# A change to a kernel

A Trainium2 kernel in raw Bass. Each change is traced through the code before it is run; then its result is given, and at the end why.

## The inputs

From the reference program:

~~~python
kernel_name = 'mk_cond_resid_d4_seqx_r4_804f51'
~~~

The reference program's inputs, by name, type and shape:

~~~text
x: float32 [128, 64, 1024]
itok_B_0_15: int32 [128]
itok_B_78_3631: int32 [128]
itok_B_1_7: int32 [128]
itok_B_8_3872: int32 [128]
L0_cond_weights: float32 [16, 64, 64]
L1_cond_log_dt: float32 [64]
L1_cond_C: float32 [64, 64, 2]
L1_cond_log_A_real: float32 [64, 64]
L1_cond_A_imag: float32 [64, 64]
L1_cond_D: float32 [64]
L2_cond_weight: float32 [1024, 1024]
L2_cond_bias: float32 [1024]
L2_cond_lora_a_weights: float32 [8, 16, 1024]
L2_cond_lora_b_weights: float32 [8, 1024, 16]
L2_cond_scaling_factors: float32 [8]
L3_cond_log_dt: float32 [64]
L3_cond_C: float32 [64, 64, 2]
L3_cond_log_A_real: float32 [64, 64]
L3_cond_A_imag: float32 [64, 64]
L3_cond_D: float32 [64]
~~~

## The kernel

This version passes the check below. Parts that the changes do not touch are left out, as marked.

~~~python
import math
from contextlib import ExitStack
import concourse.bass as bass
from concourse import mybir
ALU = mybir.AluOpType
ACT = mybir.ActivationFunctionType
F32 = mybir.dt.float32
F16 = mybir.dt.float16
I32 = mybir.dt.int32
U8 = mybir.dt.uint8
P = 128
B, C, T = 128, 64, 1024
NBLK = T // P
NID, NADAPT, RANK = 16, 8, 16
NMODE = 64
XS, WS = 32.0, 64.0
FS = XS * WS
PAIRS = B // 2
NXIN = 4
GPAIRS = 8
STEPS = PAIRS // GPAIRS
NPART = 4
HG = 4
NG = C // HG
COLS = HG * B
TB = 32
CH = 2 * C // NBLK
KROW = P + T
ROUND = 12582912.0
TWO_PI_HI = 6.28125
TWO_PI_LO = 2 * math.pi - TWO_PI_HI
LN2_HI = 0.693359375
LN2_LO = math.log(2.0) - LN2_HI
PI_CLAMP = 3.1415925
TURN = 6.2831845
def at_least(engine, semaphore, value):
    if not (isinstance(value, int) and value <= 0):
        engine.wait_ge(semaphore, value)
def build(nc, x, ids0, len1, ids2, len3, w0, ssm1, ssm3, w2, bias2, lora_a, lora_b, lora_s, out):
    with ExitStack() as ctx:
        def sem(name):
            return ctx.enter_context(nc.semaphore(name))
        def sb(name, shape, dt):
            return ctx.enter_context(nc.sbuf_tensor(name, shape, dt))
        x1_dram = nc.dram_tensor("x1_scratch", [NBLK, P, C, B], F32).ap()
        krow_t = nc.dram_tensor("krow_scratch", [2, C, 2, KROW], F16)
        krow = krow_t.ap()
        ps = ctx.enter_context(nc.psum_tensor("ps", [P, 8, 512], F32))
# ... lines 49 to 58 left out
        def part_of(tile, at_kb, kb, dt=F32):
            v = tile[:, int(at_kb * 256):int((at_kb + kb) * 256)]
            return v if dt == F32 else v.bitcast(dt)
# ... lines 62 to 65 left out
        angle_r, angle_l, turn_r, turn_own, turn_oth = [part_of(gbuf, 16 + 2 * n, 2) for n in range(5)]
# ... lines 67 to 73 left out
        steps = sb("steps", [P, 2 * TB], F32)
        d_row = sb("d_row", [1, 2 * C], F32)
        arena = sb("arena", [P, 120 * 256], F32)
        def area(at_kb, kb, dt=F32):
            return part_of(arena, at_kb, kb, dt)
# ... lines 79 to 107 left out
        pcol = small[:, 0:1]
        phase_own = small[:, 1:2]
        phase_oth = small[:, 2:3]
        quarter_own = small[:, 3:4]
        quarter_oth = small[:, 4:5]
# ... lines 113 to 127 left out
        table_step = sem("table_step")
        masks_ready = sem("masks_ready")
        params_ready = sem("params_ready")
        params_turned = sem("params_turned")
        turned_copied = sem("turned_copied")
        angles_ready = sem("angles_ready")
        sines_ready = sem("sines_ready")
        table_angles = sem("table_angles")
        table_sines = sem("table_sines")
        tables_ready = sem("tables_ready")
        k_summed = sem("k_summed")
        k_scaled = sem("k_scaled")
        k_hi = sem("k_hi")
        k_split = sem("k_split")
        krow_stored = sem("krow_stored")
        zeros_ready = sem("zeros_ready")
        w0_ready = sem("w0_ready")
        w0_hi = sem("w0_hi")
        w0_lo = sem("w0_lo")
        pick_cleared = sem("pick_cleared")
        pick_summed = sem("pick_summed")
        pick_hi_copied = sem("pick_hi_copied")
        pick_lo_copied = sem("pick_lo_copied")
        x_loaded = [sem(f"x_loaded{s}") for s in range(4)]
        x_hi = sem("x_hi")
# ... lines 153 to 159 left out
        w2_rev = sem("w2_rev")
        w2_ready = sem("w2_ready")
        w2_turned = sem("w2_turned")
        w2_hi = sem("w2_hi")
        w2_lo = sem("w2_lo")
        x1_loaded = [sem(f"x1_loaded{h}") for h in range(HG)]
        g1_loaded = [sem(f"g1_loaded{h}") for h in range(HG)]
# ... lines 167 to 187 left out
        LOT_B, LOT_A, LOT_W = 0, 1, 2
        x_pairs = x.rearrange("(n q) c t -> (q c) n t", q=2)
        def lot_target(n, part):
            if isinstance(n, int) and n == LOT_B:
                return bt[:, part, :].rearrange("p (m o) -> p m o", m=NBLK)
            if isinstance(n, int) and n == LOT_A:
                return at[:, part, :, :]
            return w2t[:, part, :, bass.ds((n - LOT_W) * P, P)]
        def turned_tiles(n):
            tiles = ps[:, 6:8, :].rearrange("p q (m o) -> p (q m) o", m=4)
            return tiles if isinstance(n, int) and n == LOT_A else tiles[:, :, ::-1]
        def half_cols(tile, half):
            return tile[0:NID, :].rearrange("i (c d) -> i c d", d=C)[:, :, half * (C // 2):(half + 1) * (C // 2)]
        def wide(tile):
            return tile.rearrange("p (h l) -> p h l", h=CH)
        block = ctx.enter_context(nc.Block())
        @block.sync
        def _(sp):
# ... lines 206 to 211 left out
            def load_x(i, m):
                k, g = m // STEPS, m % STEPS
                n = 2 * STEPS * i + m
                at_least(sp, x_hi, n - 3)
                at_least(sp, x_lo, n - 3)
                t0 = (2 * i + k) * P
                sp.dma_start(xin[:, m % 4], x_pairs[:, g * GPAIRS:(g + 1) * GPAIRS, bass.ds(t0, P)]).then_inc(x_loaded[m % 4], 16)
            def store_x1(i, k, part):
                sp.wait_ge(s0_left_out, (2 * i + k + 1) * STEPS)
                sp.wait_ge(s0_right_out, (2 * i + k + 1) * STEPS)
                d0, d1 = max(HG, part * (C // NPART)), (part + 1) * (C // NPART)
                sp.dma_start(x1_dram[bass.ds(2 * i + k, 1), :, d0:d1, :].rearrange("o p d b -> (o p) (d b)"),
                             xq[:, k, d0:d1].rearrange("p d b -> p (d b)")).then_inc(x1_stored[k][part], 16)
            STORE_AT = {3: 0, 4: 1, 6: 2, 7: 3}
            def stage0(i, first):
                for m in range(2 * STEPS):
                    k, step = m // STEPS, m % STEPS
                    load_x(i, m)
                    if step in STORE_AT and not (first and k == 0):
                        store_x1(*((i, 0) if k else (i - 1, 1)), STORE_AT[step])
# ... lines 232 to 234 left out
            def load_g(v, g, h):
                tile = (g1n[:, h % 2], g3[:, h])[v]
                src = bass.AP(krow_t, (HG * g + h) * (2 * KROW) + v * (C * 2 * KROW) + 1, [[1, P], [KROW, 2], [1, T]])
                sp.dma_start(tile, src).then_inc((g1_loaded, g3_loaded)[v][h], 16)
            def load_x1(g, h):
                src = x1_dram.rearrange("k p d b -> p d k b")[:, bass.ds(HG * g + h, 1)].rearrange("p o k b -> p (o k) b")
                sp.dma_start(x1f[:, h], src).then_inc(x1_loaded[h], 16)
            def load_g1(g, h):
                at_least(sp, g1_turned, HG * g + h - 1)
                load_g(0, g, h)
            sp.wait_ge(krow_stored, 16 + 32)
            sp.wait_ge(w2_lo, LOT_W + NBLK)
            for h in range(2):
                load_g1(0, h)
# ... lines 249 to 259 left out
            def reload_first(g, h):
                load_g1(g, h)
                sp.wait_ge(x2_hi, HG * (g - 1) + h + 1)
                sp.wait_ge(x2_lo, HG * (g - 1) + h + 1)
                load_x1(g, h)
            for h in range(HG):
                reload_first(1, h)
            def body(g, more1, more2):
                if more2:
                    for h in range(HG):
                        reload_first(g + 2, h)
                for h in range(HG):
                    sp.wait_ge(c3_past, HG * g + h + 1)
                    sp.dma_start(out[:, bass.ds(HG * g + h, 1), :].rearrange("b o t -> b (o t)"), outt[:, h]).then_inc(out_stored[h], 16)
                    if more1:
                        sp.wait_ge(c3_summed, HG * g + h + 1)
                        load_g(1, g + 1, h)
# ... lines 277 to 297 left out
            def split_lo(i, m):
                pool.wait_ge(x_hi, 2 * STEPS * i + m + 1)
                nc.gpsimd.tensor_tensor(xl[:, m % 2, :, ::-1], xin[:, m % 4], xh[:, m % 2, :, ::-1],
                                        ALU.subtract).then_inc(x_lo, 1)
# ... lines 302 to 307 left out
        def _(pe):
            for n in range(16):
                dgroup, part = n // 2, n % 2
                if n % 8 == 0:
                    pe.wait_ge(w0_hi, n // 8 + 1)
                    pe.wait_ge(w0_lo, n // 8 + 1)
                at_least(pe, (pick_hi_copied, pick_lo_copied)[part], dgroup - 3)
                src = (w0h, w0l)[part][0:NID, :].rearrange("i (c d) -> i d c", d=C)
                for e in range(8):
                    for q in range(2):
                        mm = nc.tensor.matmul(ps[q * C:(q + 1) * C, n % 8, e * PAIRS:(e + 1) * PAIRS], src[:, 8 * dgroup + e, :],
                                              onehot[:, :].rearrange("i (n q) -> i q n", q=2)[:, q, :], start=True, stop=True)
                mm.then_inc(pick_summed, 1)
            pe.wait_ge(pick_hi_copied, 8)
            pe.wait_ge(pick_lo_copied, 8)
            def turn_params():
                pe.wait_ge(params_ready, 1)
                nc.tensor.transpose(ps[:, 5, 0:NBLK], bias_rev[0:NBLK, :], ident[0:NBLK, 0:NBLK])
                for n in range(4):
                    mm = nc.tensor.transpose(ps[:, 4, n * P:(n + 1) * P], prm[:, 1024 + n * P:1024 + (n + 1) * P], ident[:, :])
                mm.then_inc(params_turned, 1)
            def sum_k(c):
                pe.wait_ge(tables_ready, c + 1)
                if isinstance(c, int) and c == 0:
                    pe.wait_ge(turned_copied, 1)
                at_least(pe, k_scaled, c)
                for h in range(CH):
                    mm = nc.tensor.matmul(ps[0:TB, 4, h * TB:(h + 1) * TB], turn_own[:, h * TB:(h + 1) * TB],
                                          turn_r[:, h * TB:(h + 1) * TB], start=True, stop=True)
                mm.then_inc(k_summed, 1)
            def turn_lot(n):
                pe.wait_ge(w2_ready, n + 1)
                at_least(pe, w2_hi, n)
                at_least(pe, w2_lo, n)
                for m in range(NBLK):
                    mm = nc.tensor.transpose(ps[:, 6 + m // 4, (m % 4) * P:(m % 4 + 1) * P], wrow_rev[:, m * P:(m + 1) * P],
                                             ident[:, :])
                mm.then_inc(w2_turned, 1)
            def stage0(i, first):
                for m in range(2 * STEPS):
                    n = 2 * STEPS * i + m
                    s = m % 2
                    k, step = m // STEPS, m % STEPS
                    blk = 2 * i + k
                    pe.wait_ge(x_hi, n + 1)
                    pe.wait_ge(x_lo, n + 1)
                    at_least(pe, s0_left_out, n - 1)
                    at_least(pe, s0_right_out, n - 1)
                    for j in range(GPAIRS):
                        o = ps[:, 2 * s + j // 4, (j % 4) * P:(j % 4 + 1) * P]
                        w = pick[:, step * GPAIRS + j]
                        nc.tensor.matmul(o, xh[:, s, j, :], w[:, 0, :], start=True, stop=False)
                        nc.tensor.matmul(o, xh[:, s, j, :], w[:, 1, :], start=False, stop=False)
                        mm = nc.tensor.matmul(o, xl[:, s, j, :], w[:, 0, :], start=False, stop=True)
                    mm.then_inc(s0_summed, 1)
                    if first and k == 0:
                        if step == 0:
                            turn_lot(LOT_B)
                        if step == 3:
                            turn_lot(LOT_A)
                        if step == 5:
                            turn_lot(LOT_W)
                    elif step == 4:
                        turn_lot(blk + LOT_W)
                    if step == 6:
                        sum_k(blk)
            pe.wait_ge(iota_done, 7)
            turn_params()
            stage0(0, True)
            with pe.Fori(1, NBLK // 2) as i:
                stage0(i, False)
            pe.wait_ge(s0_left_out, NBLK * STEPS)
            pe.wait_ge(s0_right_out, NBLK * STEPS)
            pe.wait_ge(k_scaled, NBLK)
            pe.wait_ge(w2_hi, LOT_W + NBLK)
            pe.wait_ge(w2_lo, LOT_W + NBLK)
            def conv1(g, h):
                n = HG * g + h
                b0 = 2 * (h % 2)
                pe.wait_ge(g1_turned, n + 1)
                pe.wait_ge(x1_hi, n + 1)
                pe.wait_ge(x1_lo, n + 1)
                if h < 2:
                    at_least(pe, c3_out, HG * (g - 1))
                else:
                    pe.wait_ge(c1_out, n - 1)
                products = [(0, x1h), (0, x1l), (1, x1h)]
                for d in range(NBLK):
                    for q, (part, xx) in enumerate(products):
                        w = g1[:, h, part, d * P:(d + 1) * P]
                        first, last = d == 0 and q == 0, q == 2
                        if d < 4:
                            nc.tensor.matmul(ps[:, b0, d * B:4 * B], w, xx[:, h, 0:4 - d, :],
                                             start=first, stop=(d == 3 and last))
                        lo = max(0, 4 - d)
                        mm = nc.tensor.matmul(ps[:, b0 + 1, (lo + d - 4) * B:4 * B], w, xx[:, h, lo:NBLK - d, :],
                                              start=first, stop=(d == NBLK - 1 and last))
                mm.then_inc(c1_summed, 1)
            def stage2(g):
                pe.wait_ge(x2_hi, HG * (g + 1))
                pe.wait_ge(x2_lo, HG * (g + 1))
                at_least(pe, c3_past, HG * g)
                products = [(0, x2h), (0, x2l), (1, x2h)]
                for k in range(NBLK):
                    for q, (part, xx) in enumerate(products):
                        mm = nc.tensor.matmul(ps[:, 7, :], at[:, part, k, :], xx[:, :, k, :],
                                              start=(k == 0 and q == 0), stop=(k == NBLK - 1 and q == 2))
                mm.then_inc(low_summed, 1)
                for o in range(NBLK):
                    if o >= 3:
                        pe.wait_ge(s2_out, NBLK * g + o - 2)
                    for k in range(NBLK):
                        for q, (part, xx) in enumerate(products):
                            nc.tensor.matmul(ps[:, 4 + o % 3, :], w2t[:, part, k, o * P:(o + 1) * P], xx[:, :, k, :],
                                             start=(k == 0 and q == 0), stop=False)
                    if o == 0:
                        pe.wait_ge(low_hi, g + 1)
                        pe.wait_ge(low_lo, g + 1)
                    for q, (part, xx) in enumerate([(0, lowh), (0, lowl), (1, lowh)]):
                        mm = nc.tensor.matmul(ps[:, 4 + o % 3, :], bt[:, part, o * P:(o + 1) * P], xx, start=False, stop=(q == 2))
                    mm.then_inc(s2_summed, 1)
            def conv3(g, h):
                n = HG * g + h
# ... lines 431 to 435 left out
                if h < 2:
                    pe.wait_ge(c1_out, conv1_sums_read(g, h))
                else:
                    pe.wait_ge(c3_out, n - 1)
                    pe.wait_ge(c3_past, n - 1)
                for j in range(NBLK):
                    for xx, parts in ((x3h, (0, 1)), (x3l, (0,))):
# ... lines 443 to 452 left out
                        mm = nc.tensor.matmul(ps[:, t0 + j // 4, (j % 4) * P:(j % 4 + 1) * P], w, flip[:, :],
                                              start=(xx is x3h), stop=(xx is x3l))
                mm.then_inc(c3_summed, 1)
            def conv1_sums_read(g, h):
                if isinstance(g, int) and g == NG - 1:
                    return HG * NG
                return HG * (g + 1) + 3 + h
            for h in range(HG):
                conv1(0, h)
            def body(g, more1):
                stage2(g)
                if more1:
                    for h in range(HG):
                        conv1(g + 1, h)
                for h in range(HG):
                    conv3(g, h)
# ... lines 469 to 474 left out
        def _(act):
            def load_lot(n):
                at_least(act, w2_ready, n)
                if isinstance(n, int) and n == LOT_B:
                    for a in range(NADAPT):
                        act.dma_start(wrow.rearrange("p (k a r) -> p k a r", k=NBLK, a=NADAPT)[:, :, a, :],
                                      lora_b[a].rearrange("(k o) r -> o k r", k=NBLK)).then_inc(wrow_loaded, 16)
                elif isinstance(n, int) and n == LOT_A:
                    act.dma_start(wrow, lora_a.rearrange("a r i -> (a r) i")).then_inc(wrow_loaded, 16)
                else:
                    act.dma_start(wrow, w2[bass.ds((n - LOT_W) * P, P), :]).then_inc(wrow_loaded, 16)
            def store_k(c):
                act.wait_ge(k_split, c + 1)
                rows = krow.rearrange("v h s n -> (v h) s n")[bass.ds(c * CH, CH)]
                for part, half in enumerate((kh, kl)):
                    act.dma_start(rows[:, part, P:].rearrange("h (a b) -> a h b", a=TB),
                                  half[0:TB, :].rearrange("a (h b) -> a h b", h=CH)).then_inc(krow_stored, 16)
            for v in range(2):
                rows = slice(v * C, (v + 1) * C)
# ... lines 494 to 507 left out
            act.wait_ge(angles_ready, 1)
            nc.scalar.activation(prm[:, 640:832], prm[:, 640:832], ACT.Sin).then_inc(sines_ready, 1)
            nc.scalar.activation(prm[:, 832:896], prm[:, 512:576], ACT.Tanh, scale=0.5).then_inc(sines_ready, 1)
            act.wait_ge(w0_ready, 1)
            for half in range(2):
                nc.scalar.activation(half_cols(w0h, half), half_cols(w0n, half), ACT.Copy, scale=FS).then_inc(w0_hi, 1)
            act.wait_ge(pick_cleared, 1)
            for dgroup in range(8):
                act.wait_ge(pick_summed, 2 * dgroup + 1)
                for q in range(2):
                    rows = slice(q * C, (q + 1) * C)
                    e = nc.scalar.activation(pick[rows, :, 0, q * C + 8 * dgroup:q * C + 8 * dgroup + 8],
                                             ps[rows, 2 * dgroup % 8, :].rearrange("p (e n) -> p n e", e=8), ACT.Copy)
                e.then_inc(pick_hi_copied, 1)
            def copy_turned():
                act.wait_ge(params_turned, 1)
                nc.scalar.activation(turned.rearrange("p n r -> p (n r)"), ps[:, 4, :], ACT.Copy).then_inc(turned_copied, 1)
            def chunk_sines(c):
                act.wait_ge(table_angles, c + 1)
                nc.scalar.activation(turn_r, turn_r, ACT.Sin, bias=phase_own, scale=-TURN)
                nc.scalar.activation(turn_own, turn_own, ACT.Sin, bias=phase_own, scale=-TURN)
                nc.scalar.activation(turn_oth, turn_oth, ACT.Sin, bias=phase_oth, scale=-TURN)
                nc.scalar.activation(angle_r, angle_r, ACT.Exp)
                nc.scalar.activation(angle_l, angle_l, ACT.Exp).then_inc(table_sines, 1)
            def scale_k(c):
                act.wait_ge(k_summed, c + 1)
                nc.scalar.activation(kf[0:TB, :], ps[0:TB, 4, :], ACT.Copy, scale=WS).then_inc(k_scaled, 1)
            def lot_hi(n):
                act.wait_ge(w2_turned, n + 1)
                nc.scalar.activation(act_gate, pcol, ACT.Copy)
                nc.scalar.activation(lot_target(n, 0), turned_tiles(n), ACT.Copy,
                                     scale=WS).then_inc(w2_hi, 1)
            def split_hi(i, m):
                n = 2 * STEPS * i + m
                act.wait_ge(x_loaded[m % 4], 4 * 16 * i + 16 * (m // 4 + 1))
                at_least(act, s0_summed, n - 1)
                nc.scalar.activation(xh[:, m % 2, :, ::-1], xin[:, m % 4], ACT.Copy).then_inc(x_hi, 1)
            def copy_left(i, m):
                k, g = m // STEPS, m % STEPS
                if g == 0:
                    for part in range(NPART):
                        at_least(act, x1_stored[k][part], 16 * i)
                    at_least(act, x1_kept, 2 * i + k - 1)
                act.wait_ge(s0_summed, 2 * STEPS * i + m + 1)
                nc.scalar.activation(xq[:, k, :, 16 * g:16 * g + 8], ps[:, 2 * (m % 2), :].rearrange("p (b d) -> p d b", d=C),
                                     ACT.Copy).then_inc(s0_left_out, 1)
            def stage0(i, first):
                for m in range(2 * STEPS):
                    k, step = m // STEPS, m % STEPS
                    blk = 2 * i + k
                    split_hi(i, m)
                    if m:
                        copy_left(i, m - 1)
                    if first and k == 0:
                        if step == 0:
                            copy_turned()
                        if step == 1:
                            load_lot(LOT_A)
                            lot_hi(LOT_B)
                        if step == 3:
                            load_lot(LOT_W)
                        if step == 4:
                            lot_hi(LOT_A)
                        if step == 6:
                            lot_hi(LOT_W)
                    else:
                        if step == 0:
                            load_lot(blk + LOT_W)
                        if step == 2:
                            store_k(blk - 1)
                        if step == 5:
                            lot_hi(blk + LOT_W)
                    if step == 3:
                        chunk_sines(blk)
                    if step == 7:
                        scale_k(blk)
                copy_left(i, 2 * STEPS - 1)
            stage0(0, True)
            with act.Fori(1, NBLK // 2) as i:
                stage0(i, False)
            store_k(NBLK - 1)
            def x1_split_hi(g, h):
                if isinstance(g, int) and g == 0:
                    act.wait_ge(x1_kept, NBLK)
                else:
                    act.wait_ge(x1_loaded[h], 16 * g)
                nc.scalar.activation(x1h[:, h], x1f[:, h], ACT.Copy, scale=XS / FS).then_inc(x1_hi, 1)
            def x2_split_hi(g, h):
                act.wait_ge(c1_out, HG * g + h + 1)
                nc.scalar.activation(x2h[:, h], x1f[:, h], ACT.Copy, scale=XS / FS).then_inc(x2_hi, 1)
            for h in range(HG):
                x1_split_hi(0, h)
            for h in range(HG):
# ... lines 601 to 603 left out
            def body(g, more1, more2):
                act.wait_ge(low_scaled, g + 1)
                nc.scalar.activation(lowh.rearrange("p (h b) -> p h b", h=HG), lowf, ACT.Copy).then_inc(low_hi, 1)
                for o in range(NBLK):
                    act.wait_ge(s2_summed, NBLK * g + o + 1)
                    nc.scalar.activation(x3h[:, :, o, :], ps[:, 4 + o % 3, :].rearrange("p (h b) -> p h b", h=HG), ACT.Identity,
                                         bias=biasx[:, o:o + 1], scale=XS / FS).then_inc(x3_hi, 1)
                if more1:
                    for h in range(HG):
                        x2_split_hi(g + 1, h)
                for h in range(HG):
                    act.wait_ge(c3_summed, HG * g + h + 1)
                    at_least(act, out_stored[h], 16 * g)
                    nc.scalar.activation(outt[:, h].rearrange("p (n c) -> p n c", n=2), ps[:, 2 * (h % 2):2 * (h % 2) + 2, :],
                                         ACT.Copy, scale=1.0 / FS).then_inc(c3_out, 1)
                    if more2:
                        x1_split_hi(g + 2, h)
# ... lines 621 to 626 left out
        def _(dve):
            step = [0]
            def link(ins):
                step[0] += 1
                ins.then_inc(dve_step, 1)
                dve.wait_ge(dve_step, step[0])
# ... lines 633 to 646 left out
            def col(n, w=64):
                return prm[:, 64 * n:64 * n + w]
            def exp_exact(dst, src, w, t1, t2, t3):
                link(ts(t1, src, 1.0 / math.log(2.0), ROUND, ALU.mult, ALU.add))
                link(ts(t1, t1, ROUND, None, ALU.subtract))
                link(stt(t2, t1, -LN2_HI, src, ALU.mult, ALU.add))
                link(stt(t2, t1, -LN2_LO, t2, ALU.mult, ALU.add))
                link(ts(t3, t2, 1.0 / 5040, None, ALU.mult))
                for c in (720, 120, 24, 6, 2, 1):
                    link(stt(t3, t3, 1.0 / c, t2, ALU.add, ALU.mult))
                link(ts(t3, t3, 1.0, None, ALU.add))
                link(ts(t1.bitcast(I32), t1, 127.0, 8388608.0, ALU.add, ALU.mult))
                link(tt(dst, t3, t1, ALU.mult))
            def turns(dst, src, tmp, quarter, phase):
                link(ts(tmp, src, 1.0 / (2 * math.pi), quarter, ALU.mult, ALU.add))
                link(ts(tmp, tmp, ROUND, ROUND, ALU.add, ALU.subtract))
                link(stt(dst, tmp, -TWO_PI_HI, src, ALU.mult, ALU.add))
                link(stt(dst, tmp, -TWO_PI_LO, dst, ALU.mult, ALU.add))
                link(ts(dst, dst, phase, PI_CLAMP, ALU.add, ALU.min))
                link(ts(dst, dst, -PI_CLAMP, None, ALU.max))
# ... lines 667 to 683 left out
            link(tt(t[4], ai, ai, ALU.mult))
            link(tt(t[4], t[4], t[5], ALU.add))
            link(nc.vector.reciprocal(t[7], t[4]))
            dve.wait_ge(w0_loaded, 64)
            diag = w0n[0:NID, 0:C * C]
            diag = bass.AP(diag.tensor, diag.offset, [diag.ap[0], [C + 1, C]])
            ts(diag, diag, 1.0, None, ALU.add).then_inc(w0_ready, 1)
            link(ts(rank_adapter, pcol, 1.0 / RANK, -0.5 + 0.5 / RANK, ALU.mult, ALU.add))
            link(ts(rank_adapter, rank_adapter, ROUND, ROUND, ALU.add, ALU.subtract))
            dve.wait_ge(consts_loaded, 16 * (NADAPT + 1))
            link(ts(rank_scale, rank_scale, XS / FS, None, ALU.mult))
            ts(adapter_scale[:, :], idf[:, 2, :], rank_adapter, rank_scale, ALU.is_equal, ALU.mult)
            nc.vector.tensor_copy(bias_rev[0:NBLK, ::-1], biasn[0:NBLK, :])
            link(ts(quarter_own, pcol, float(C), 0.25, ALU.is_lt, ALU.mult))
            link(ts(quarter_oth, quarter_own, -1.0, 0.25, ALU.mult, ALU.add))
            for n, (half, quarter) in enumerate(((half_own, quarter_own), (half_oth, quarter_oth))):
                ts(half[:, 0:1], quarter, 0.5, None, ALU.subtract)
                ts(half[:, 1:2], quarter, 0.5, None, ALU.add)
            link(ts(phase_own, quarter_own, 2 * math.pi, None, ALU.mult))
            link(ts(phase_oth, quarter_oth, 2 * math.pi, None, ALU.mult))
            dve.wait_ge(sines_ready, 2)
            sin, cos, sinh2, tanh = col(10), col(11), col(12), col(13)
            link(ts(t[1], t[6], 1.0, None, ALU.add))
            link(tt(t[1], t[1], tanh, ALU.mult))
            link(tt(t[1], t[1], cos, ALU.mult))
            link(tt(t[2], sinh2, sinh2, ALU.mult))
            link(stt(t[1], t[2], -2.0, t[1], ALU.mult, ALU.add))
            link(tt(t[2], t[6], sin, ALU.mult))
            cr = prm[:, 192:320].rearrange("p (n r) -> p r n", r=2)[:, 0, :]
            ci = prm[:, 192:320].rearrange("p (n r) -> p r n", r=2)[:, 1, :]
            def complex_mult(o_re, o_im, a_re, a_im, b_re, b_im, t1):
                link(tt(o_re, a_re, b_re, ALU.mult))
                link(tt(t1, a_im, b_im, ALU.mult))
                link(tt(o_re, o_re, t1, ALU.subtract))
                link(tt(o_im, a_re, b_im, ALU.mult))
                link(tt(t1, a_im, b_re, ALU.mult))
                link(tt(o_im, o_im, t1, ALU.add))
            complex_mult(t[8], t[9], cr, ci, t[1], t[2], t[3])
            link(ts(t[10], ai, -1.0, None, ALU.mult))
# ... lines 723 to 733 left out
            ts(big[:, 448:512], t[12], -2.0, None, ALU.mult)
            ts(d_row[0:1, :], prm[0:1, 320:448], 1.0, WS, ALU.add, ALU.mult).then_inc(params_ready, 1)
            for half in range(2):
                dve.wait_ge(w0_hi, half + 1)
                stt(half_cols(w0l, half), half_cols(w0n, half), FS, half_cols(w0h, half), ALU.mult, ALU.subtract).then_inc(w0_lo, 1)
            dve.wait_ge(pick_cleared, 1)
            for dgroup in range(8):
                dve.wait_ge(pick_summed, 2 * dgroup + 2)
                for q in range(2):
                    rows = slice(q * C, (q + 1) * C)
                    e = nc.vector.tensor_copy(pick[rows, :, 1, q * C + 8 * dgroup:q * C + 8 * dgroup + 8],
                                              ps[rows, (2 * dgroup + 1) % 8, :].rearrange("p (e n) -> p n e", e=8))
                e.then_inc(pick_lo_copied, 1)
            right_l = steps[:, 0:TB].rearrange("p (o l) -> p o l", o=1).to_broadcast([P, CH, TB])
            left_l = steps[:, TB:2 * TB].rearrange("p (o l) -> p o l", o=1).to_broadcast([P, CH, TB])
            NLINK = 16
            def table_link(ins, c, n):
                ins.then_inc(table_step, 1)
                dve.wait_ge(table_step, NLINK * c + n)
            def param(c, n):
                return turned[:, n, bass.ds(c * CH, CH)].rearrange("p (h o) -> p h o", o=1).to_broadcast([P, CH, TB])
            def round_off(tile, angle, quarter, half, c, n):
                table_link(ts(tile, angle, quarter, ROUND, ALU.add, ALU.add), c, n)
                table_link(stt(tile, tile, ROUND, angle, ALU.subtract, ALU.subtract), c, n + 1)
                table_link(ts(tile, tile, half[:, 0:1], half[:, 1:2], ALU.max, ALU.min), c, n + 2)
            def right_angles(c):
                at_least(dve, k_summed, c)
                table_link(tt(wide(angle_r), param(c, 1), right_l, ALU.mult), c, 1)
                round_off(turn_r, angle_r, quarter_own, half_own, c, 2)
            def left_angles(c):
                table_link(tt(wide(angle_l), param(c, 1), left_l, ALU.mult), c, 5)
                round_off(turn_own, angle_l, quarter_own, half_own, c, 6)
                round_off(turn_oth, angle_l, quarter_oth, half_oth, c, 9)
            def decays(c):
                tt(wide(angle_r), param(c, 0), right_l, ALU.mult)
                tt(wide(angle_l), param(c, 0), left_l, ALU.mult).then_inc(table_angles, 1)
            def combine(c):
                dve.wait_ge(table_sines, c + 1)
                table_link(tt(turn_r, turn_r, angle_r, ALU.mult), c, 12)
                table_link(tt(wide(turn_own), wide(turn_own), param(c, 2), ALU.mult), c, 13)
                table_link(tt(wide(turn_oth), wide(turn_oth), param(c, 3), ALU.mult), c, 14)
                table_link(tt(turn_own, turn_own, turn_oth, ALU.add), c, 15)
                tt(turn_own, turn_own, angle_l, ALU.mult).then_inc(tables_ready, 1)
            def split_k(c):
                dve.wait_ge(k_scaled, c + 1)
                dve.wait_ge(krow_stored, 32 * c + 16)
                k0 = wide(kf)[0:1, :, 0]
                table_link(tt(k0, k0, d_row[0:1, bass.ds(c * CH, CH)], ALU.add), c, 16)
                nc.vector.tensor_copy(kh[0:TB, :], kf[0:TB, :]).then_inc(k_hi, 1)
                dve.wait_ge(k_hi, c + 1)
                tt(kl[0:TB, :], kf[0:TB, :], kh[0:TB, :], ALU.subtract).then_inc(k_split, 1)
            def lot_ready(n):
                dve.wait_ge(wrow_loaded, 16 * (NADAPT + n))
                at_least(dve, w2_turned, n)
                src = wrow.rearrange("p (m i) -> p m i", m=NBLK)
                dst = wrow_rev.rearrange("p (m i) -> p m i", m=NBLK)
                if isinstance(n, int) and n == LOT_B:
                    nc.vector.tensor_copy(wrow_rev, wrow).then_inc(w2_ready, 1)
                elif isinstance(n, int) and n == LOT_A:
                    nc.vector.tensor_copy(dst[:, :, ::-1], src).then_inc(w2_ready, 1)
                else:
                    nc.vector.tensor_copy(dst[:, :, ::-1], src).then_inc(w2_rev, 1)
                    dve.wait_ge(w2_rev, n - LOT_W + 1)
                    own = wrow_rev[:, bass.ds((n - LOT_W) * P, P)]
                    stt(own, flip[:, :], XS, own, ALU.mult, ALU.add).then_inc(w2_ready, 1)
            def lot_lo(n):
                dve.wait_ge(w2_hi, n + 1)
                stt(lot_target(n, 1), turned_tiles(n), WS, lot_target(n, 0),
                    ALU.mult, ALU.subtract).then_inc(w2_lo, 1)
            def copy_right(i, m):
                k, g = m // STEPS, m % STEPS
                if g == 0:
                    for part in range(NPART):
                        at_least(dve, x1_stored[k][part], 16 * i)
                dve.wait_ge(s0_summed, 2 * STEPS * i + m + 1)
                nc.vector.tensor_copy(xq[:, k, :, 16 * g + 8:16 * g + 16],
                                      ps[:, 2 * (m % 2) + 1, :].rearrange("p (b d) -> p d b", d=C)).then_inc(s0_right_out, 1)
            def keep_x1(i, k):
                blk = 2 * i + k
                dve.wait_ge(s0_left_out, (blk + 1) * STEPS)
                dve.wait_ge(s0_right_out, (blk + 1) * STEPS)
                ts(x1f[:, :, bass.ds(blk, 1), :].rearrange("p h o b -> p (h o) b"), xq[:, k, 0:HG, :], 1.0, None,
                   ALU.mult).then_inc(x1_kept, 1)
            def turned_bias():
                dve.wait_ge(params_turned, 1)
                ts(biasx[:, :], ps[:, 5, 0:NBLK], XS, None, ALU.mult)
                dve.wait_ge(turned_copied, 1)
            def stage0(i, first):
                for m in range(2 * STEPS):
                    k, step = m // STEPS, m % STEPS
                    blk = 2 * i + k
                    if m:
                        copy_right(i, m - 1)
                    if step == 1 and not (first and k == 0):
                        keep_x1(*((i, 0) if k else (i - 1, 1)))
                    if first and k == 0:
                        if step == 0:
                            lot_ready(LOT_B)
                            turned_bias()
                            right_angles(0)
                        if step == 1:
                            left_angles(0)
                        if step == 2:
                            decays(0)
                            lot_ready(LOT_A)
                            lot_lo(LOT_B)
                        if step == 4:
                            lot_ready(LOT_W)
                            combine(0)
                        if step == 5:
                            lot_lo(LOT_A)
                        if step == 7:
                            lot_lo(LOT_W)
                            split_k(0)
                    else:
                        if step == 0:
                            right_angles(blk)
                        if step == 1:
                            left_angles(blk)
                        if step == 2:
                            decays(blk)
                        if step == 3:
                            lot_ready(blk + LOT_W)
                        if step == 4:
                            combine(blk)
                        if step == 6:
                            lot_lo(blk + LOT_W)
                        if step == 7:
                            split_k(blk)
                copy_right(i, 2 * STEPS - 1)
            stage0(0, True)
            with dve.Fori(1, NBLK // 2) as i:
                stage0(i, False)
            keep_x1(NBLK // 2 - 1, 1)
            def turn_g1(g, h):
                dve.wait_ge(g1_loaded[h], 16 * (g + 1))
                at_least(dve, c1_summed, HG * (g - 1) + h + 1)
                if isinstance(g, int) and g == 0 and h == HG - 1:
                    dve.wait_ge(krow_stored, 16 + 32 * NBLK)
                nc.vector.tensor_copy(g1[:, h].rearrange("p s (d t) -> p (s d) t", t=P)[:, :, ::-1],
                                      g1n[:, h % 2].rearrange("p s (d t) -> p (s d) t", t=P)).then_inc(g1_turned, 1)
            gate = small[:, 40:40 + 2 * HG]
            dve.wait_ge(masks_ready, NBLK + 1)
            def x1_split_lo(g, h):
                dve.wait_ge(x1_hi, HG * g + h + 1)
                stt(x1l[:, h], x1f[:, h], XS / FS, x1h[:, h], ALU.mult, ALU.subtract).then_inc(x1_lo, 1)
            def take_conv1(g, h):
                dve.wait_ge(c1_summed, HG * g + h + 1)
                nc.vector.memset(gate[:, h:h + 1], 0.0)
                b0 = 2 * (h % 2)
                nc.vector.copy_predicated(x1f[:, h].rearrange("p k b -> p (k b)"), mask1[:, :, :].rearrange("p k b -> p (k b)"),
                                          ps[:, b0:b0 + 2, :].rearrange("p n c -> p (n c)")).then_inc(c1_out, 1)
            def x2_split_lo(g, h):
                dve.wait_ge(x2_hi, HG * g + h + 1)
                stt(x2l[:, h], x1f[:, h], XS / FS, x2h[:, h], ALU.mult, ALU.subtract).then_inc(x2_lo, 1)
            def conv1(g):
                for h in range(HG):
                    take_conv1(g, h)
                    if h:
                        x2_split_lo(g, h - 1)
                x2_split_lo(g, HG - 1)
# ... lines 895 to 901 left out
            def body(g, more1, more2):
# ... lines 903 to 908 left out
                def lo3(o):
                    dve.wait_ge(s2_out, NBLK * g + o + 1)
                    tt(x3l[:, :, o, :], x3f[:, o % 2], x3h[:, :, o, :], ALU.subtract).then_inc(x3_lo, 1)
                for o in range(NBLK):
# ... lines 913 to 915 left out
                    ts(x3f[:, o % 2], ps[:, 4 + o % 3, :].rearrange("p (h b) -> p h b", h=HG), XS / FS, biasx[:, o:o + 1],
                       ALU.mult, ALU.add).then_inc(s2_out, 1)
                    if o:
                        lo3(o - 1)
# ... lines 920 to 936 left out
_INS = ['x', 'itok_B_0_15', 'itok_B_78_3631', 'itok_B_1_7', 'itok_B_8_3872', 'L0_cond_weights',
# ... lines 938 to 940 left out
def kernel(**inputs):
# ... lines 942 to 947 left out
    for name in _INS:
        a = _np.ascontiguousarray(inputs[name])
        arrays[f"in_{name}_dram"] = a
        ap[name] = nc.dram_tensor(f"in_{name}_dram", a.shape, _mybir.dt.from_np(a.dtype), kind="ExternalInput").ap()
    out = nc.dram_tensor("out_0_dram", (B, C, T), _mybir.dt.float32, kind="ExternalOutput").ap()
    def ssm(p):
        return tuple(ap[f"{p}_cond_{n}"] for n in ("log_dt", "C", "log_A_real", "A_imag", "D"))
# ... lines 955 to 960 left out
~~~

## The check

Each version is built for the chip and then run in the instruction-level simulator with its race detector on. The run must end, and the outputs must be finite and agree with the reference within bounds. A version can fail by a data race, a semaphore race, a deadlock, NaN or inf, wrong values, a read of memory that it has not written, or a refusal by the build. The simulator fills memory that was never written with NaN and refuses most reads of bytes that still belong to an earlier tile.

## Change 1, to the kernel above

~~~diff
--- before.py
+++ after.py
@@ -326,23 +326,26 @@
                 for n in range(4):
                     mm = nc.tensor.transpose(ps[:, 4, n * P:(n + 1) * P], prm[:, 1024 + n * P:1024 + (n + 1) * P], ident[:, :])
                 mm.then_inc(params_turned, 1)
-            def sum_k(c):
-                pe.wait_ge(tables_ready, c + 1)
-                if isinstance(c, int) and c == 0:
-                    pe.wait_ge(turned_copied, 1)
-                at_least(pe, k_scaled, c)
-                for h in range(CH):
+            def sum_k(c, half):
+                if half == 0:
+                    pe.wait_ge(tables_ready, c + 1)
+                    if isinstance(c, int) and c == 0:
+                        pe.wait_ge(turned_copied, 1)
+                    at_least(pe, k_scaled, c)
+                for h in range(half * (CH // 2), (half + 1) * (CH // 2)):
                     mm = nc.tensor.matmul(ps[0:TB, 4, h * TB:(h + 1) * TB], turn_own[:, h * TB:(h + 1) * TB],
                                           turn_r[:, h * TB:(h + 1) * TB], start=True, stop=True)
                 mm.then_inc(k_summed, 1)
-            def turn_lot(n):
-                pe.wait_ge(w2_ready, n + 1)
-                at_least(pe, w2_hi, n)
-                at_least(pe, w2_lo, n)
-                for m in range(NBLK):
+            def turn_lot(n, pieces=range(4)):
+                if 0 in pieces:
+                    pe.wait_ge(w2_ready, n + 1)
+                    at_least(pe, w2_hi, n)
+                    at_least(pe, w2_lo, n)
+                for m in range(2 * pieces[0], 2 * pieces[-1] + 2):
                     mm = nc.tensor.transpose(ps[:, 6 + m // 4, (m % 4) * P:(m % 4 + 1) * P], wrow_rev[:, m * P:(m + 1) * P],
                                              ident[:, :])
-                mm.then_inc(w2_turned, 1)
+                if 3 in pieces:
+                    mm.then_inc(w2_turned, 1)
             def stage0(i, first):
                 for m in range(2 * STEPS):
                     n = 2 * STEPS * i + m
@@ -367,15 +370,18 @@
                             turn_lot(LOT_A)
                         if step == 5:
                             turn_lot(LOT_W)
-                    elif step == 4:
-                        turn_lot(blk + LOT_W)
-                    if step == 6:
-                        sum_k(blk)
+                    else:
+                        if step < 2:
+                            sum_k(blk - 1, step)
+                        if 3 <= step < 7:
+                            turn_lot(blk + LOT_W, range(step - 3, step - 2))
             pe.wait_ge(iota_done, 7)
             turn_params()
             stage0(0, True)
             with pe.Fori(1, NBLK // 2) as i:
                 stage0(i, False)
+            for half in range(2):
+                sum_k(NBLK - 1, half)
             pe.wait_ge(s0_left_out, NBLK * STEPS)
             pe.wait_ge(s0_right_out, NBLK * STEPS)
             pe.wait_ge(k_scaled, NBLK)
@@ -522,15 +528,20 @@
             def copy_turned():
                 act.wait_ge(params_turned, 1)
                 nc.scalar.activation(turned.rearrange("p n r -> p (n r)"), ps[:, 4, :], ACT.Copy).then_inc(turned_copied, 1)
-            def chunk_sines(c):
-                act.wait_ge(table_angles, c + 1)
-                nc.scalar.activation(turn_r, turn_r, ACT.Sin, bias=phase_own, scale=-TURN)
-                nc.scalar.activation(turn_own, turn_own, ACT.Sin, bias=phase_own, scale=-TURN)
-                nc.scalar.activation(turn_oth, turn_oth, ACT.Sin, bias=phase_oth, scale=-TURN)
-                nc.scalar.activation(angle_r, angle_r, ACT.Exp)
-                nc.scalar.activation(angle_l, angle_l, ACT.Exp).then_inc(table_sines, 1)
+            def chunk_sines(c, step):
+                if step == 3:
+                    act.wait_ge(table_angles, 2 * c + 1)
+                    nc.scalar.activation(turn_r, turn_r, ACT.Sin, bias=phase_own, scale=-TURN)
+                if step == 4:
+                    act.wait_ge(table_angles, 2 * c + 2)
+                    nc.scalar.activation(turn_own, turn_own, ACT.Sin, bias=phase_own, scale=-TURN)
+                if step == 5:
+                    nc.scalar.activation(turn_oth, turn_oth, ACT.Sin, bias=phase_oth, scale=-TURN)
+                if step == 6:
+                    nc.scalar.activation(angle_r, angle_r, ACT.Exp)
+                    nc.scalar.activation(angle_l, angle_l, ACT.Exp).then_inc(table_sines, 1)
             def scale_k(c):
-                act.wait_ge(k_summed, c + 1)
+                act.wait_ge(k_summed, 2 * (c + 1))
                 nc.scalar.activation(kf[0:TB, :], ps[0:TB, 4, :], ACT.Copy, scale=WS).then_inc(k_scaled, 1)
             def lot_hi(n):
                 act.wait_ge(w2_turned, n + 1)
@@ -574,17 +585,17 @@
                         if step == 0:
                             load_lot(blk + LOT_W)
                         if step == 2:
+                            scale_k(blk - 1)
+                        if step == 4:
                             store_k(blk - 1)
-                        if step == 5:
+                        if step == 7:
                             lot_hi(blk + LOT_W)
-                    if step == 3:
-                        chunk_sines(blk)
-                    if step == 7:
-                        scale_k(blk)
+                    chunk_sines(blk, step)
                 copy_left(i, 2 * STEPS - 1)
             stage0(0, True)
             with act.Fori(1, NBLK // 2) as i:
                 stage0(i, False)
+            scale_k(NBLK - 1)
             store_k(NBLK - 1)
             def x1_split_hi(g, h):
                 if isinstance(g, int) and g == 0:
@@ -757,15 +768,14 @@
                 table_link(stt(tile, tile, ROUND, angle, ALU.subtract, ALU.subtract), c, n + 1)
                 table_link(ts(tile, tile, half[:, 0:1], half[:, 1:2], ALU.max, ALU.min), c, n + 2)
             def right_angles(c):
-                at_least(dve, k_summed, c)
+                at_least(dve, k_summed, 2 * c)
                 table_link(tt(wide(angle_r), param(c, 1), right_l, ALU.mult), c, 1)
                 round_off(turn_r, angle_r, quarter_own, half_own, c, 2)
+                tt(wide(angle_r), param(c, 0), right_l, ALU.mult).then_inc(table_angles, 1)
             def left_angles(c):
                 table_link(tt(wide(angle_l), param(c, 1), left_l, ALU.mult), c, 5)
                 round_off(turn_own, angle_l, quarter_own, half_own, c, 6)
                 round_off(turn_oth, angle_l, quarter_oth, half_oth, c, 9)
-            def decays(c):
-                tt(wide(angle_r), param(c, 0), right_l, ALU.mult)
                 tt(wide(angle_l), param(c, 0), left_l, ALU.mult).then_inc(table_angles, 1)
             def combine(c):
                 dve.wait_ge(table_sines, c + 1)
@@ -830,41 +840,36 @@
                         if step == 0:
                             lot_ready(LOT_B)
                             turned_bias()
-                            right_angles(0)
-                        if step == 1:
-                            left_angles(0)
                         if step == 2:
-                            decays(0)
                             lot_ready(LOT_A)
                             lot_lo(LOT_B)
                         if step == 4:
                             lot_ready(LOT_W)
-                            combine(0)
                         if step == 5:
                             lot_lo(LOT_A)
                         if step == 7:
                             lot_lo(LOT_W)
-                            split_k(0)
                     else:
                         if step == 0:
-                            right_angles(blk)
-                        if step == 1:
-                            left_angles(blk)
+                            combine(blk - 1)
+                            if not (first and blk == 1):
+                                lot_lo(blk - 1 + LOT_W)
                         if step == 2:
-                            decays(blk)
+                            lot_ready(blk + LOT_W)
                         if step == 3:
-                            lot_ready(blk + LOT_W)
-                        if step == 4:
-                            combine(blk)
-                        if step == 6:
-                            lot_lo(blk + LOT_W)
-                        if step == 7:
-                            split_k(blk)
+                            split_k(blk - 1)
+                    if step == 1:
+                        right_angles(blk)
+                    if step == 2:
+                        left_angles(blk)
                 copy_right(i, 2 * STEPS - 1)
             stage0(0, True)
             with dve.Fori(1, NBLK // 2) as i:
                 stage0(i, False)
             keep_x1(NBLK // 2 - 1, 1)
+            lot_lo(NBLK - 1 + LOT_W)
+            combine(NBLK - 1)
+            split_k(NBLK - 1)
             def turn_g1(g, h):
                 dve.wait_ge(g1_loaded[h], 16 * (g + 1))
                 at_least(dve, c1_summed, HG * (g - 1) + h + 1)
~~~

### Trace

1. The diff, hunk by hunk.
 - PE `sum_k(c, half)`: the `CH = 16` matmuls into `ps[0:TB, 4, ...]` become two groups of 8; each call increments `k_summed`, so a chunk gives 2. The waits on `tables_ready`, `turned_copied` and `k_scaled` stay in half 0.
 - PE `turn_lot(n, pieces)`: transposes into banks 6 and 7 in pieces of two; waits in piece 0, `w2_turned` in piece 3.
 - PE `stage0`: outside block 0, `sum_k(blk - 1, step)` at steps 0 and 1, transposes at steps 3 to 6; two `sum_k(NBLK - 1, half)` after the loop.
 - ACT `chunk_sines(c, step)`: spread over steps 3 to 6, waiting on `table_angles` at `2c + 1` and `2c + 2`. `scale_k` waits on `k_summed` at `2 * (c + 1)`.
 - ACT `stage0`: `scale_k(blk - 1)` at step 2, `store_k(blk - 1)` at 4, `lot_hi` at 7; a tail `scale_k(NBLK - 1)`.
 - DVE `right_angles`, `left_angles`: each ends with its decay product and one `table_angles` increment; `decays` goes.
 - DVE `stage0`: `combine(blk - 1)` and `lot_lo` at step 0, `right_angles(blk)` at 1, `lot_ready` and `left_angles(blk)` at 2, `split_k(blk - 1)` at 3; tails after the loop.

2. PE split. `range(half * (CH // 2), (half + 1) * (CH // 2))` gives h = 0..7 and 8..15, columns 0..255 and 256..511 of bank 4. Each matmul has `start=True, stop=True`, so nothing accumulates across the halves. The Trainium skill's PSUM page says a first matmul clears written-bits over the bank but not the data, so half 1 leaves half 0's sums intact. The count is 2 per chunk and `scale_k` waits for `2 * (c + 1)`, `right_angles` for `2 * c`. These agree.

3. Does bank 4 still hold the parameter transposes when `sum_k(0, 0)` runs? It keeps `pe.wait_ge(turned_copied, 1)`, because `blk - 1` is the int 0 in the unrolled trip. `copy_turned` increments that after its read. Closed by that line.

4. Transposes for lot n = 3 (blk 1). Pieces at steps 3, 4, 5, 6 cover m = 0..1, 2..3, 4..5, 6..7: eight tiles. Piece 0 waits for `w2_ready >= 4`, given by `lot_ready(3)` at DVE step 2, and for `w2_hi` and `w2_lo` at 3, given by the block 0 lots. `wrow_rev` is next written by `lot_ready(4)` after `at_least(dve, w2_turned, n)` with n = 4, which piece 3 of lot 3 satisfies. ACT `lot_hi(3)` at step 7 waits for `w2_turned >= 4`. Consistent.

5. Sines of chunk 0. `right_angles(0)` at DVE step 1 rounds into `turn_r`, each link waited on, then overwrites `angle_r` with the decay product. Could that overwrite an angle still being read? The last reader of `angle_r` is the `stt` of `round_off`, link 3, and its completion is waited on before link 4. `table_angles` becomes 1 and ACT's step 3 wait is `2*0 + 1`. After `left_angles(0)` it is 2, and step 4 waits for 2. `turn_own` and `turn_oth` are fully linked before that increment. The ACT Exp of `angle_r` at step 6 comes after both waits. No overlap.

6. `combine(0)` now runs in block 1 at step 0, waiting for `table_sines >= 1`, which ACT gives at step 6 of block 0. It uses links 12 to 15 and raises `tables_ready` to 1. PE's `sum_k(0, 0)` after the m = 8 matmuls waits for exactly 1. So PE proceeds, and at m = 9 `sum_k(0, 1)` brings `k_summed` to 2.

7. The link counter must be checked, because the order of its users moved. The helper is not in the diff:
 `ins.then_inc(table_step, 1)` and `dve.wait_ge(table_step, NLINK * c + n)`, with `NLINK = 16`.
 It expects links 1 to 16 of chunk c to have been issued before link 1 of chunk c + 1. Link 16 is in `split_k`: `table_link(tt(k0, k0, d_row[...], ALU.add), c, 16)`, also unchanged.
 In the old order, `split_k(0)` ran at step 7 of block 0 and `right_angles(1)` at step 0 of block 1. In the new order `right_angles(blk)` is at step 1 and `split_k(blk - 1)` is at step 3 of the same block. Does link 1 of chunk 1 then wait for an increment that comes later in the same stream?

8. The count by hand on DVE:
 - block 0 step 1, `right_angles(0)`: links 1, 2, 3, 4; `table_step` = 4. The new decay product increments `table_angles`, not this.
 - block 0 step 2, `left_angles(0)`: link 5, links 6 to 8, links 9 to 11; `table_step` = 11.
 - block 1 step 0, `combine(0)`: links 12 to 15; `table_step` = 15. Its last `tt` increments `tables_ready`.
 - block 1 step 1, `right_angles(1)`: `k_summed >= 2` passes by step 6. Then `tt(wide(angle_r), ...)` increments `table_step` to 16, and the wait is for `16 * 1 + 1` = 17.
 The missing increment is link 16 of chunk 0, in `split_k(0)` at block 1 step 3, behind this wait on the same engine.

9. Could another instruction supply the 17th increment? In the printed lines `table_step` is incremented only inside `table_link`, and every caller is a DVE function listed above. `link` uses `dve_step`. Nothing on PE, ACT, sync or gpsimd in the printed code names it. DVE waits in program order, so it stays at 16 against 17 for ever.

10. What follows elsewhere: `copy_right(0, 9)` is never issued, so `s0_right_out` stops at 9. PE at n = 10 needs `n - 1` = 9 and passes, at n = 11 needs 10 and stops; ACT stops on `s0_summed`, and the rest drains behind it. No increment comes from these.

11. Remaining places, briefly. `scale_k(0)` at ACT step 2 waits for `k_summed >= 2`, before `store_k(0)` at step 4: sound in order. The tail has `combine(7)` then `split_k(7)`, with PE and ACT tails matching. No earlier access in block 0 was found unordered: its lots keep their previous waits, and `turned_bias` still waits on `turned_copied` before `param` is read.

12. Weighing: the operands are those of the passing code, so a refusal is not indicated, and no race was found before the stop. The counter mismatch is independent of timing and is met in the first unrolled pass, at tile 9. Forecast: the run hangs with DVE waiting on `table_step` for 17 while it stands at 16.

Verdict before the run: it deadlocks (chance of passing: 2 in 100).

### Result

The version deadlocked.

~~~text
DeadlockException: Deadlock detected!
simulate(): machine quiescent with 50 timeline(s) still parked — deadlock:
  core 0 I-122: parked on SemWait { wait: SyncWait { sync_type: semaphore, id: 133, ant_name: Some("x_hi"), wait_mode: sem_ge_reg, wait_value: None, wait_reg: Some("SP_tmp_119") }, receive_overhead_ns: 0 }
  core 0 I-1371: parked on SemWait { wait: SyncWait { sync_type: semaphore, id: 137, ant_name: Some("s0_right_out"), wait_mode: sem_ge_imm, wait_value: Some(10), wait_reg: None }, receive_overhead_ns: 29 }
~~~

## Trying a fix

Steps 7 to 9 found it: link 16 of chunk 0 lies behind link 1 of chunk 1. The printed `s0_right_out` wait for 10 is PE's at n = 11, as step 10 foretold. `split_k` needs its own count; `k_hi` serves, with `NLINK` 15, keeping the new schedule.

~~~diff
--- before.py
+++ after.py
@@ -758,5 +758,5 @@
             right_l = steps[:, 0:TB].rearrange("p (o l) -> p o l", o=1).to_broadcast([P, CH, TB])
             left_l = steps[:, TB:2 * TB].rearrange("p (o l) -> p o l", o=1).to_broadcast([P, CH, TB])
-            NLINK = 16
+            NLINK = 15
             def table_link(ins, c, n):
                 ins.then_inc(table_step, 1)
@@ -789,7 +789,8 @@
                 dve.wait_ge(krow_stored, 32 * c + 16)
                 k0 = wide(kf)[0:1, :, 0]
-                table_link(tt(k0, k0, d_row[0:1, bass.ds(c * CH, CH)], ALU.add), c, 16)
+                tt(k0, k0, d_row[0:1, bass.ds(c * CH, CH)], ALU.add).then_inc(k_hi, 1)
+                dve.wait_ge(k_hi, 2 * c + 1)
                 nc.vector.tensor_copy(kh[0:TB, :], kf[0:TB, :]).then_inc(k_hi, 1)
-                dve.wait_ge(k_hi, c + 1)
+                dve.wait_ge(k_hi, 2 * c + 2)
                 tt(kl[0:TB, :], kf[0:TB, :], kh[0:TB, :], ALU.subtract).then_inc(k_split, 1)
             def lot_ready(n):
~~~

`table_step` now gains 15 per chunk, all before the next chunk's link 1, so `right_angles(1)` waits for 16 and gets it. `k_hi` gains two per chunk, each waited on in `split_k`. The risks are a left-out user of `k_hi`, and the loads released by `w2_lo` at 10, which now precedes `combine(7)`: their tile, whose definition is left out, could share the table buffers and race. The printed lines show neither, so a pass is more likely. Chance of passing: 80 in 100.

The patched version passed the check.

The pass confirms that the count was the only fault the check met, and neither risk of the forecast showed; the patched version was not run on a chip. The patch cures the fault: `k_hi` takes over the wait after the `k0` add, and the change's schedule is kept whole, with no overlap given up. That no left-out line waits on `k_hi` was a guess, which the pass supports.

## Why change 1 failed

A wait for at least a count passes only if enough increments are issued without going through that wait. `table_link` waits for `NLINK * c + n`, so link 1 of a chunk may follow only when the whole of the chunk before has been counted. Before the change, `split_k(c)` preceded `right_angles(c + 1)` in the DVE's own order, and nothing else protected the count.

The code decides the case. A chip would hang too: no other printed increment exists, and the Trainium skill's page on debugging hangs lists unsatisfiable semaphore waits as a cause (not run).

The trace in hindsight. The forecast was right, and for the real cause: step 8 holds. The message bears out step 10's PE stop at n = 11.

One statement in step 10 is false: "ACT stops on `s0_summed`". At m = 11 `split_hi` needs 10 and `copy_left` of tile 10 needs 11, and PE has given 11. ACT then meets `chunk_sines(1, 3)`, which waits for `table_angles` at 3 while it stands at 2, so ACT stops there.

Step 9 rests on printed lines only, since parts of the sync and gpsimd code are left out; the deadlock settles that doubt. The trace named no second fault, and the patched version met none.

To carry over. When a change reorders calls that share one counted semaphore with a fixed number of increments per chunk, recount the total at each wait in the new issue order, including the last link of the old chunk against the first link of the next.
